# A change to a kernel

A Trainium2 kernel in raw Bass. Each change is traced through the code before it is run; then its result is given, and at the end why.

## The inputs

From the reference program:

~~~python
kernel_name = 'mk_vit_tower_postln_d2_tok_img512_r4_1fc5e0'
~~~

The reference program's inputs, by name, type and shape:

~~~text
x: float32 [32, 3, 96, 96]
L0_tok_W_main: float32 [64, 768]
L0_tok_b_main: float32 [64]
L0_tok_W_sx: float32 [16, 768]
L0_tok_b_sx: float32 [16]
L0_tok_W_sy: float32 [16, 768]
L0_tok_b_sy: float32 [16]
L0_tok_ln_g: float32 [128]
L0_tok_ln_b: float32 [128]
L0_attn_ke_w1: float32 [128, 128]
L0_attn_ke_b1: float32 [128]
L0_attn_ke_w2: float32 [128, 64]
L0_attn_ke_b2: float32 [64]
L0_attn_qe_w1: float32 [128, 128]
L0_attn_qe_b1: float32 [128]
L0_attn_qe_w2: float32 [128, 64]
L0_attn_qe_b2: float32 [64]
L0_attn_amp_w: float32 [128, 64]
L0_attn_amp_b: float32 [64]
L0_attn_v_w: float32 [128, 128]
L0_attn_v_b: float32 [128]
L0_attn_ln_g: float32 [128]
L0_attn_ln_b: float32 [128]
L0_attn_out_w: float32 [128, 128]
L0_attn_out_b: float32 [128]
L0_ffn_gamma: float32 [128]
L0_ffn_beta: float32 [128]
L0_ffn_Wd: float32 [64, 128, 128]
L0_ffn_spline_bases: float32 [64, 128, 16]
L0_ffn_spline_slopes: float32 [64, 128, 16]
L0_ffn_Wu: float32 [64, 128, 128]
L0_ffn_scale: float32 [64]
L1_attn_W_qkvb: float32 [1544, 128]
L1_attn_W_o: float32 [128, 512]
L1_attn_ln_g: float32 [128]
L1_attn_ln_b: float32 [128]
L1_ffn_gate_w: float32 [8, 128]
L1_ffn_w1: float32 [8, 512, 128]
L1_ffn_w2: float32 [8, 128, 512]
L1_ffn_w3: float32 [8, 512, 128]
L1_ffn_sw1: float32 [512, 128]
L1_ffn_sw2: float32 [128, 512]
~~~

## The kernel

This version passes the check below. Parts that the changes do not touch are left out, as marked.

~~~python
from contextlib import ExitStack
import concourse.bass as bass
from concourse import mybir
from concourse.alu_op_type import AluOpType as ALU
F32 = mybir.dt.float32
BF16 = mybir.dt.bfloat16
I32 = mybir.dt.int32
U8 = mybir.dt.uint8
ACT = mybir.ActivationFunctionType
X = mybir.AxisListType.X
D = 128
NIMG, NPATCH = 32, 36
TI = 11
PI = 3 * NPATCH
NI = TI * PI
NT = 9
N = NT * 128
IMG = 12 * 12
KF = 96
NBLK = (NIMG + 1) * IMG
# ... lines 21 to 23 left out
BELOW1 = 0.99999994
E0, E1 = 64, 8
# ... lines 26 to 37 stand in the diff
    at, o = {}, 0
    for n, w in CONST:
        at[n] = (o, o + w)
        o += w
    return at, o
CAT, NCONST = places()
def vit_kernel(nc, A, out, stop=99, dbg=None):
    with ExitStack() as ctx:
        def sb(name, shape, dt=F32):
            return ctx.enter_context(nc.sbuf_tensor(name, shape, dt))
        cst = sb("cst", [128, NCONST])
        C = {n: cst[:, a:b] for n, (a, b) in CAT.items()}
        rows = sb("rows", [128, len(ROWS) * 128])
        R = {n: rows[:, i * 128:(i + 1) * 128] for i, n in enumerate(ROWS)}
# ... lines 52 to 54 left out
        regA = sb("regA", [128, 2 * NBLK])
# ... lines 56 to 59 left out
        regW = sb("regW", [128, 2 * E0 * 128])
        wd, wu = regW[:, 0:E0 * 128], regW[:, E0 * 128:]
        W1 = E1 * INNER
        w1, w3, w2 = regW[:, 0:W1], regW[:, W1:2 * W1], regW[:, 2 * W1:3 * W1]
        sw1, sw2 = regW[:, 3 * W1:3 * W1 + INNER], regW[:, 3 * W1 + INNER:3 * W1 + 2 * INNER]
        gate = sb("gate", [128, E1])
        tokw = sb("tokw", [KF, 8 * 256])
# ... lines 67 to 73 stand in the diff
        mv = sb("mv", [128, TI, 2])
        rstd = sb("rstd", [128, TI])
        mhalf = sb("mhalf", [128, TI])
# ... lines 77 to 83 stand in the diff
        tsig8 = sb("tsig8", [128, E0], BF16)
        csigb = sb("csigb", [128, E0], BF16)
# ... lines 86 to 90 left out
        small = sb("small", [128, 16])
        srow = sb("srow", [128, E0])
# ... lines 93 to 100 stand in the diff
        def heads(t):
            return t[:, 0:NH * 128].rearrange("p (h f) -> p h f", h=NH)
# ... lines 103 to 107 left out
        rhs_v = regW[:, 15392:15904].rearrange("p (h e) -> p h e", h=NH)
        delta = B[0][:, 0:NH * 65].rearrange("p (h e) -> p h e", h=NH)
# ... lines 110 to 121 stand in the diff
        S = {}
        def sems(*names):
# ... lines 124 to 143 stand in the diff
        def done(eng, ins, name):
            post(ins, name)
            eng.wait_ge(S[name], count[name])
# ... lines 147 to 158 left out
        def _(sp):
# ... lines 160 to 175 left out
            sp.wait_ge(S["tok_ps"], 3)
# ... lines 177 to 183 stand in the diff
                for n, v in (("in_wd", 16), ("in_wu", 16), ("in_att", 16), ("in_tab", 32), ("in_qkv", 48)):
                    sp.wait_ge(S[n], v)
            if stop == 1:
                sp.wait_ge(S["h0_ready"], 1)
                sp.dma_start(dbg[0:PI, :], HA[0:PI, :, :].rearrange("p a b -> p (a b)")).then_inc(S["stored"], 16)
            elif stop == 2:
                sp.wait_ge(S["h1b_ready"], 3)
                sp.dma_start(dbg[:, 0:N], HB[:, 0:NT, :].rearrange("p a b -> p (a b)")).then_inc(S["stored"], 16)
            elif stop == 3:
                sp.wait_ge(S["h2_ready"], 1)
                sp.dma_start(dbg[:, 0:N], HA[:, 0:NT, :].rearrange("p a b -> p (a b)")).then_inc(S["stored"], 16)
            elif stop == 4:
                sp.wait_ge(S["h3_ready"], 1)
                sp.dma_start(dbg[:, 0:N], HB[:, 0:NT, :].rearrange("p a b -> p (a b)")).then_inc(S["stored"], 16)
# ... lines 198 to 202 left out
        def _(pe):
# ... lines 204 to 303 left out
            for t in range(NT):
                for i, w in enumerate((tsig8, csigb)):
# ... lines 306 to 312 stand in the diff
                        nc.tensor.matmul(ps[:, j * E:(j + 1) * E], trib[:] if i == j else oneb[:], oh[:, i, 0, 0:E],
                                         start=(i == 0), stop=(i == j))
                M = dup * E
                for i in range(NT):
                    last = nc.tensor.matmul(ps[0:M, 1024:1025], oh[:, i, 0:dup, 0:E], oneb[:, 0:1],
                                            start=(i == 0), stop=(i == NT - 1))
                post(last, "rank_ps")
                pe.wait_ge(S["cnt_ready"], r + 1)
                cnt = small[0:E, 0:1]
                tri = C["triS"][0:E, 0:E]
                for d in range(dup):
                    nc.tensor.matmul(ps[d * E:d * E + E, 1536:1537], tri, cnt, start=True, stop=True)
# ... lines 325 to 342 stand in the diff
                for j in range(NT):
                    last = nc.tensor.matmul(ps[:, 1536 + j * 128:1536 + (j + 1) * 128], pos[:, j:j + 1].to_broadcast([128, 128]),
                                            I, start=True, stop=True)
                post(last, "rows_ps")
            def sort(src, r):
                for j in range(NT):
                    n = r * 18 + j
                    if j == 0:
                        pe.wait_ge(S["posrow_ready"], r + 1)
                    pe.wait_ge(S["perm_made"], n + 1)
# ... lines 353 to 356 left out
            def zero_acc():
                for b, (s, e) in enumerate(TILES9):
                    nc.tensor.matmul(bank(5 + b, (e - s) * 128), zb[:, 0:128], zb[:, 0:(e - s) * 128], start=True, stop=False,
                                     skip_group_check=True)
            def unsort(src, r):
                zero_acc()
                for s_ in range(NT):
                    n = r * 18 + 9 + s_
                    pe.wait_ge(S["perm_made"], n + 1)
                    for i in range(NT):
                        last = nc.tensor.matmul(ps[:, 2560 + i * 128:2560 + (i + 1) * 128],
# ... lines 368 to 395 stand in the diff
            for g in range(GRID):
                for c in range(3):
# ... lines 398 to 406 left out
                    post(last, "tab_ps")
# ... lines 408 to 415 stand in the diff
            def l1_tile(j):
# ... lines 417 to 420 left out
                nc.tensor.transpose(ps[:, 1664:1792], xm[:, 0, :], I).then_inc(S["xT_ps"], 1)
# ... lines 422 to 424 left out
                nc.tensor.matmul(bank(3, NH), xm[:, 1, :], qkvw[:, 1536:1536 + NH], start=True, stop=True).then_inc(S["qkv_ps"], 1)
# ... lines 426 to 517 left out
            for c in range(4):
                for g in range(3):
# ... lines 520 to 522 left out
                    post(nc.tensor.matmul(ps[:, o:o + 384], sw1[:, c * 128:(c + 1) * 128], B[0][:, g * 384:(g + 1) * 384],
# ... lines 524 to 572 stand in the diff
            act.wait_ge(S["in_const"], 64)
            for c in range(3):
                act.wait_ge(S["tok_ps"], c + 1)
                post(nc.scalar.activation(B[1][:, c * CH:(c + 1) * CH], ps[:, 2 * c * 512:2 * c * 512 + CH], ACT.Identity,
                                          bias=Cc["tok_bias"]), "tok_own")
# ... lines 578 to 599 left out
            for g, (a, b) in enumerate(TILES4):
                o = consume(J["v"] + g)
                post(nc.scalar.activation(HB[0:PI, a:b, :], ps[0:PI, o:o + (b - a) * 128].rearrange("p (t d) -> p t d", d=128),
# ... lines 603 to 612 stand in the diff
            for g, (a, b) in enumerate(TILES4):
                o = consume(J["rnT"] + g)
                if g == 0:
                    act.wait_ge(S["job_used"], J["rnT"])
                    act.wait_ge(S["kq_ready"], 2)
                post(nc.scalar.activation(B[1][:, a * PI:b * PI], ps[:, o:o + (b - a) * PI], ACT.Identity,
                                          scale=Cc["ln_g"], bias=Cc["ln_b"]), "job_used")
# ... lines 620 to 635 left out
            for g, (a, b) in enumerate(TILES9):
                o = consume(J["z1T"] + g)
                post(nc.scalar.activation(sgT[:, a * 128:b * 128], ps[:, o:o + (b - a) * 128], ACT.Sign,
                                          scale=Cc["gamma"], bias=Cc["beta"]), "job_used")
# ... lines 640 to 648 stand in the diff
            act.wait_ge(S["pairs_ready"], 1)
# ... lines 650 to 659 stand in the diff
                def w(name, c):
                    act.wait_ge(S[name], j * PER[name] + c)
                w("xT_ps", 1)
                nc.scalar.activation(xm[:, 1, :], ps[:, 1664:1792], ACT.Copy).then_inc(S["xT_done"], 1)
# ... lines 664 to 668 left out
                nc.scalar.activation(relus[:, :, 66:130], qk, ACT.Relu, scale=-1.0).then_inc(S["relu_done"], 1)
                w("rv_done", 0)
                nc.scalar.activation(vals, ps[:, 1024:1536].rearrange("p (h e) -> p h e", h=NH), ACT.Copy)
                nc.scalar.activation(hsc[:, 0, :], bank(3, NH), ACT.Sigmoid).then_inc(S["vb_done"], 1)
# ... lines 673 to 689 left out
                nc.scalar.activation(B[1][:, 0:512], ps[:, 512:1024], ACT.Copy).then_inc(S["ot_done"], 1)
# ... lines 691 to 694 left out
            act.wait_ge(S["h3T_ps"], 1)
            post(nc.scalar.activation(B[0][:, 0:N], ps[:, 0:N], ACT.Copy), "h3T_ready")
            n = 0
            for c in range(4):
                for g in range(3):
                    act.wait_ge(S["s1_ps"], n + 1)
                    o = (6 + n % 2) * 512
                    post(nc.scalar.activation(gs[:, c * N + g * 384:c * N + (g + 1) * 384], ps[:, o:o + 384], ACT.Gelu), "s1_used")
# ... lines 703 to 741 stand in the diff
            nc.gpsimd.memset(zb[:], 0.0).then_inc(S["consts_made"], 1)
            nc.gpsimd.memset(oneb[:], 1.0).then_inc(S["consts_made"], 1)
# ... lines 744 to 749 stand in the diff
            pool.wait_ge(S["in_tab"], 32)
            done(pool, nc.gpsimd.tensor_copy(tab_hi, tab), "pool_step")
            done(pool, nc.gpsimd.tensor_tensor(tab, tab, tab_hi, ALU.subtract), "pool_step")
            nc.gpsimd.tensor_copy(tab_hi[E0:128, :], tab[E0:128, :])
            done(pool, nc.gpsimd.tensor_copy(tab_lo, tab[0:E0, :]), "pool_step")
            done(pool, nc.gpsimd.tensor_tensor(tab_lo, tab[0:E0, :], tab_lo, ALU.subtract), "tab_split")
            inv_sqrt(2, PI, TI)
            inv_sqrt(3, PI, TI)
# ... lines 758 to 763 stand in the diff
            def l1_tile(j):
                for h in range(2):
                    pool.wait_ge(S["nt_done"], j * PER["nt_done"] + h + 1)
                    nc.gpsimd.tensor_tensor(ww[:, 4 * h:4 * h + 4, :], C["ident"].unsqueeze(1).to_broadcast([128, 4, 128]),
                                            nt[:, 4 * h:4 * h + 4, :], ALU.subtract).then_inc(S["w_done"], 1)
            for j in range(NT):
                l1_tile(j)
# ... lines 771 to 776 stand in the diff
            def step(ins):
                done(dve, ins, "dve_step")
            def norm(src, dst, p, t, n, stats_done=False):
# ... lines 780 to 786 left out
                post(nc.vector.tensor_scalar(rstd[0:p, 0:t], mv[0:p, 0:t, 1], EPS, None, ALU.add), "var_ready")
                dve.wait_ge(S["rstd_ready"], n)
# ... lines 789 to 794 left out
            def affine(buf, p, t, g, b, name):
                step(nc.vector.tensor_tensor(buf[0:p, 0:t, :], buf[0:p, 0:t, :], over_tiles(g, p, t), ALU.mult))
# ... lines 797 to 803 stand in the diff
                far = ps[:, (2 * c + 1) * 512:(2 * c + 1) * 512 + CH]
# ... lines 805 to 821 left out
                return
# ... lines 823 to 835 stand in the diff
                n = J["score"] + g
# ... lines 837 to 841 left out
                dve.sem_inc(S["job_used"], 1)
# ... lines 843 to 883 left out
            step(nc.vector.tensor_tensor(oh[:, :, 0, :], key[:], kmax[:].unsqueeze(2).to_broadcast([128, NT, E0]), ALU.is_equal))
# ... lines 885 to 891 stand in the diff
                dve.wait_ge(S["start_ps"], r + 1)
                step(nc.vector.tensor_copy(small[0:M, 1:2], ps[0:M, 1536:1537]))
                step(nc.vector.tensor_tensor(small[0:M, 2:3], small[0:M, 1:2], small[0:M, 0:1], ALU.add))
                step(nc.vector.tensor_copy(srow[:, 0:E], ps[:, 2048:2048 + E]))
                step(nc.vector.tensor_tensor(rk[:, :, 0:E], ps[:, 0:NT * E].rearrange("p (t e) -> p t e", e=E),
# ... lines 897 to 931 stand in the diff
                    if n >= 2:
                        dve.wait_ge(S["perm_used"], n - 1)
                    post(nc.vector.tensor_scalar(B[1 + j % 2][:, 0:N], C["slot"], pos[:, j:j + 1], None, ALU.is_equal), "perm_made")
            def perm_from(r):
                for s_ in range(NT):
                    n = r * 18 + 9 + s_
# ... lines 938 to 957 stand in the diff
            step(nc.vector.tensor_copy(cell, u))
# ... lines 959 to 965 left out
            for g in range(GRID):
                m = masks[:, g % 2, :]
                step(nc.vector.tensor_scalar(m, u, float(g), None, ALU.is_ge))
                for c in range(3):
                    dve.wait_ge(S["tab_ps"], n + 1)
                    o = 1536 + (n % 2) * 1024
                    src = ps[:, o:o + 1024].rearrange("p (v n) -> p v n", v=2)[:, :, 0:384]
                    dst = picked[:, :, c * 384:(c + 1) * 384]
                    if g == 0:
                        ins = nc.vector.tensor_copy(dst, src)
                    else:
                        ins = nc.vector.copy_predicated(dst, m[:, c * 384:(c + 1) * 384].unsqueeze(1).to_broadcast([128, 2, 384]), src)
                    done(dve, ins, "tab_used")
# ... lines 979 to 985 stand in the diff
                last = nc.vector.tensor_scalar(HA[:, t, :], ps[:, 2560 + t * 128:2560 + (t + 1) * 128], scl[:, t:t + 1], None, ALU.mult)
# ... lines 987 to 992 left out
            def l1_tile(j):
# ... lines 994 to 996 left out
                def own(ins):
                    steps[0] += 1
                    ins.then_inc(S["l1_step"], 1)
# ... lines 1000 to 1082 left out
            done(dve, nc.vector.tensor_tensor(wtop[:], kmax[:], kmax[:], ALU.subtract), "top_ready")
            step(nc.vector.tensor_tensor(lg, lg, kmax[:].unsqueeze(2).to_broadcast([128, NT, E1]), ALU.is_equal))
            step(nc.vector.tensor_tensor(lg, lg, C["prefer"].unsqueeze(1).to_broadcast([128, NT, E1]), ALU.mult))
            step(nc.vector.tensor_reduce(kmax[:], lg, X, ALU.max))
            done(dve, nc.vector.tensor_tensor(oh[:, :, 0, 0:E1], lg, kmax[:].unsqueeze(2).to_broadcast([128, NT, E1]), ALU.is_equal), "oh_ready")
# ... lines 1088 to 1112 stand in the diff
                last = nc.vector.tensor_scalar(HA[:, t, :], ps[:, 2560 + t * 128:2560 + (t + 1) * 128], scl[:, t:t + 1], None, ALU.mult)
# ... lines 1114 to 1118 left out
def pack(a):
# ... lines 1120 to 1180 left out
    c["tile_end"] = np.broadcast_to(np.arange(1, 9) * 128, (128, 8))
    c["expert1"] = np.broadcast_to(np.arange(1, E0 + 1), (128, E0))
    c["invnorm"] = 1.0 / np.sqrt((np.arange(128) % NPATCH + 1) * 64.0)[:, None]
# ... lines 1184 to 1190 stand in the diff
    c["keybias"] = np.broadcast_to(-4096.0 * (e // 8) - e % 8, (128, E0))
# ... lines 1192 to 1205 left out
~~~

## The check

Each version is built for the chip and then run in the instruction-level simulator with its race detector on. The run must end, and the outputs must be finite and agree with the reference within bounds. A version can fail by a data race, a semaphore race, a deadlock, NaN or inf, wrong values, a read of memory that it has not written, or a refusal by the build. The simulator fills memory that was never written with NaN and refuses most reads of bytes that still belong to an earlier tile.

## Change 1, to the kernel above

~~~diff
--- before.py
+++ after.py
@@ -26,12 +26,13 @@
 GRID = 16
 NH, HD = 8, 64
 INNER = 512
-K0, K1 = E0 + NT - 1, E1 + NT - 1
+NOV = NT - 1
+GRP = 4
 TILES4 = [(0, 4), (4, 8), (8, 11)]
 TILES9 = [(0, 4), (4, 8), (8, 9)]
 CONST = [("ident", 128), ("maskimg", PI), ("maskN", 128), ("maskC", 128), ("maskS", 128), ("triS", 128), ("triI", 128),
-         ("slot", N), ("tile_end", 8), ("expert1", E0), ("invnorm", 1), ("sin_scale", 1), ("sin_bias", 1), ("kcol", 1),
-         ("slotcol", NT), ("keybias", E0), ("prefer", E1), ("ecol", 1), ("one", 1)]
+         ("slot", N), ("tile_end", 8), ("expert1", E0), ("invnorm", 1), ("sin_scale", 1), ("sin_bias", 1), ("kcol", 1), ("k128", 1),
+         ("slotcol", NT), ("keybias", E0), ("prefer", E1), ("one", 1)]
 ROWS = ["tok_g", "tok_b", "v_b", "out_b", "l1_g", "l1_b"]
 COLS = ["tok_bias", "ke_b1", "qe_b1", "ke_b2", "qe_b2", "amp_b", "ln_g", "ln_b", "gamma", "beta"]
 def places():
@@ -67,7 +68,7 @@
         attw = sb("attw", [128, 7 * 128])
         qkvw = sb("qkvw", [128, 3 * 512 + 8])
         wo = sb("wo", [128, 4 * 128])
-        B = [sb(f"B{i}", [128, NI]) for i in range(6)]
+        B = [sb(f"B{i}", [128, NI if i < 4 else N + 128]) for i in range(6)]
         HA = sb("HA", [128, TI, 128])
         HB = sb("HB", [128, TI, 128])
         stats = sb("stats", [128, TI, 6])
@@ -77,7 +78,6 @@
         zb = sb("zb", [128, 512], BF16)
         oneb = sb("oneb", [128, 128], BF16)
         trib = sb("trib", [128, 128], BF16)
-        ecolb = sb("ecolb", [128, 1], BF16)
         sgT = sb("sgT", [128, N], BF16)
         tsum = sb("tsum", [128, E0])
         csum = sb("csum", [128, 8])
@@ -93,8 +93,8 @@
         pos = sb("pos", [128, NT])
         ohs = sb("ohs", [128, N], BF16)
         k64 = sb("k64", [128, 6, E0])
-        erow = sb("erow", [128, K0])
-        offs = sb("offs", [128, 2, K0], I32)
+        offs = sb("offs", [128, E0 + NOV], I32)
+        ovx = sb("ovx", [128, NOV], I32)
         xm = sb("xm", [128, 4, 128])
         scl = sb("scl", [128, NT])
         masks = sb("masks", [128, 2, N], U8)
@@ -110,12 +110,13 @@
         resid = B[0][:, 520:520 + 512].rearrange("p (h e) -> p h e", h=NH)
         nt, ct, smm, nn, n2 = (heads(B[i]) for i in range(1, 6))
         ww, n2t = heads(sb("ww", [128, NH * 128])), heads(sb("n2t", [128, NH * 128]))
+        ov_wd, ov_wu = (t.rearrange("p h f -> p (h f)") for t in (ww, n2t))
         sums = sb("sums", [128, 16])
         hsc = sb("hsc", [128, 6, NH])
         gs = regA[:, 0:4 * N]
         sg = regA[:, 4608:5632].rearrange("p (u i) -> p u i", u=2)
         gg = regA[:, 5632:6656].rearrange("p (u i) -> p u i", u=2)
-        gT = regA[:, 6656:7680].rearrange("p (u i) -> p u i", u=2)
+        ov1 = regW[:, 13312:16384].rearrange("p (u w i) -> p u w i", u=2, w=3)
         ps = ctx.enter_context(nc.psum_tensor("ps", [128, 4096], F32))
         def bank(b, n=512, p=128):
             return ps[0:p, b * 512:b * 512 + n]
@@ -124,20 +125,29 @@
             for n in names:
                 S[n] = ctx.enter_context(nc.semaphore(n))
         sems("in_const", "in_tok", "in_blocks0", "in_blocks1", "in_blocks2", "in_wd", "in_wu", "in_att", "in_tab", "in_qkv", "in_ffn", "stored")
-        sems("dve_step", "act_step", "pool_step", "consts_made", "var_ready", "rstd_ready")
+        sems("dve_step", "act_step", "pool_step", "consts_made", "pads_zero", "var_ready", "rstd_ready")
         sems("tok_ps", "tok_own", "tok_used", "h0_ready", "job_ps", "job_used", "z0_ready", "phase_held", "kq_ready", "score_ready",
              "retr_ready", "h1_ready", "h1b_ready", "z1_ready", "dve_h1b", "tab_rest", "y_final", "sgT_ready", "sig_ready", "key_ps", "key_used")
         sems("oh_ready", "rank_ps", "cnt_ready", "start_ps", "route_cols", "rows_ps", "pair_cols", "pairs_ps", "pairs_ready",
-             "perm_made", "perm_used", "sorted_ps", "sorted_ready", "xm_ready", "xm_used",
-             "accs_copied", "hT_ps", "hn_ready", "posrow_ready")
+             "perm_made", "perm_used", "sorted_ps", "sorted_ready", "win_ps", "win_copied", "ov0_ready", "yT_ps",
+             "accs_copied", "hn_ready", "posrow_ready")
         sems("tab_split", "tab_ps", "tab_used", "mask_ready", "mask_used", "hs_ready", "h2_ready", "h2T_ready", "rows_used")
         sems("xst_ready", "qkv_ps", "relu_done", "vb_done", "prod_done", "ft_ps", "ft_done", "gram_ps", "nt_done", "cs_done",
              "n_ps", "n_done", "w_done", "n2_ps", "n2_done", "a_ps", "a_done", "n4_done", "x_ps", "x8_done", "e_ps",
              "d_done", "t_ps", "q_done", "o_ps", "o_done", "ot_ps", "ot_done", "y_ps", "y_done", "l1_step", "xT_ps", "xT_done", "rv_done")
         sems("h3_ready", "h3T_ready", "gate_ps", "s1_ps", "s1_used", "sh_ps", "up_ps", "silu_done", "up_used", "g_done",
-             "gT_ps", "gT_done", "y1_ps", "h3T_ps", "top_ready", "wtop_exp", "es_copied")
+             "y1_ps", "y1_copied", "ov1_ready", "ffn_wd_used", "h3T_ps", "top_ready", "wtop_exp", "es_copied")
         block = ctx.enter_context(nc.Block())
         count = {}
+        WG = (E0 + NOV) // GRP
+        def window_starts(eng, a, n):
+            return nc.values_load_multi_w_load_instructions(
+                offs[0:1, a:a + n], engines=[eng.engine], min_val=0, max_val=N,
+                skip_runtime_bounds_check_because="slots, from counts of the N tokens, or N for the padding")[1]
+        def late_weights(eng, a, n, top):
+            return nc.values_load_multi_w_load_instructions(
+                ovx[0:1, a:a + n], engines=[eng.engine], min_val=0, max_val=top,
+                skip_runtime_bounds_check_because="an expert's number times its width, zero for unused windows")[1]
         def post(ins, name):
             ins.then_inc(S[name], 1)
             count[name] = count.get(name, 0) + 1
@@ -177,7 +187,7 @@
             load(tab[0:E0, :], A["tab"], "in_tab")
             load(tab[E0:128, :], A["tab"], "in_tab")
             if stop > 3:
-                sp.wait_ge(S["xm_used"], 4 + 2 * K0)
+                sp.wait_ge(S["win_ps"], 2 * WG)
                 for dst, n in ((w1, "w1"), (w3, "w3"), (w2, "w2"), (sw1, "sw1"), (sw2, "sw2")):
                     load(dst, A[n], "in_ffn")
             if stop < 5:
@@ -306,7 +316,7 @@
                     last = nc.tensor.matmul(ps[:, t * E0:(t + 1) * E0], sgT[:, t * 128:(t + 1) * 128], w[:],
                                             start=(i == 0), stop=(i == 1))
             post(last, "key_ps")
-            def route(E, K, r, dup):
+            def route(E, r, dup):
                 pe.wait_ge(S["oh_ready"], r + 1)
                 for j in range(NT):
                     for i in range(j + 1):
@@ -325,18 +335,14 @@
                 post(nc.tensor.matmul(ps[:, 2048:2048 + E], cnt.to_broadcast([E, 128]), tri, start=True, stop=True), "start_ps")
                 pe.wait_ge(S["route_cols"], r + 1)
                 o = 2560
-                pairs, first = small[0:E, 6:7], small[0:E, 3:4]
-                nc.tensor.matmul(ps[0:K, o:o + E], pairs.to_broadcast([E, K]), C["triI"][0:E, 0:E], start=True, stop=True)
-                nc.tensor.matmul(ps[0:K, o + 64:o + 64 + E], pairs.to_broadcast([E, K]), tri, start=True, stop=True)
-                nc.tensor.matmul(ps[0:K, o + 128:o + 128 + E], first.to_broadcast([E, K]), I[0:E, 0:E], start=True, stop=True)
-                for g, (a, b) in enumerate(TILES9):
-                    last = nc.tensor.matmul(ps[:, g * 512:g * 512 + (b - a) * 128], ecolb[0:E, 0:1].to_broadcast([E, 128]),
-                                     ohs[0:E, a * 128:b * 128], start=True, stop=True)
-                post(last, "rows_ps")
+                late, late128, last_slot = small[0:E, 3:4], small[0:E, 4:5], small[0:E, 5:6]
+                nc.tensor.matmul(ps[0:NOV, o:o + E], late.to_broadcast([E, NOV]), C["triI"][0:E, 0:E], start=True, stop=True)
+                nc.tensor.matmul(ps[0:NOV, o + 64:o + 64 + E], late.to_broadcast([E, NOV]), tri, start=True, stop=True)
+                nc.tensor.matmul(ps[0:NOV, o + 128:o + 128 + E], last_slot.to_broadcast([E, NOV]), I[0:E, 0:E], start=True, stop=False)
+                post(nc.tensor.matmul(ps[0:NOV, o + 128:o + 128 + E], late128.to_broadcast([E, NOV]), tri, start=False, stop=True), "rows_ps")
                 pe.wait_ge(S["pair_cols"], r + 1)
-                for c in range(3):
-                    last = nc.tensor.matmul(ps[:, 3072 + c * 128:3072 + c * 128 + K],
-                                            small[0:K, 8 + c:9 + c].to_broadcast([K, 128]), I[0:K, 0:K],
+                for c in range(2):
+                    last = nc.tensor.matmul(ps[0:1, 3072 + c * 128:3072 + c * 128 + NOV], small[0:NOV, 9 + c:10 + c], I[0:NOV, 0:NOV],
                                             start=True, stop=True)
                 post(last, "pairs_ps")
                 pe.wait_ge(S["pairs_ready"], r + 1)
@@ -368,28 +374,29 @@
                                                 B[1 + n % 2][:, i * 128:(i + 1) * 128], src[:, s_, :],
                                                 start=False, stop=(s_ == NT - 1), skip_group_check=True)
                     post(last, "perm_used")
-            def pair_products(w, K, n0):
-                zero_acc()
-                with pe.Fori(0, K // 4) as quad:
-                    k = quad * 4
-                    for u in range(4):
-                        et = pe.value_load(offs[0:1, 0, bass.ds(k + u, 1)], min_val=0, max_val=(E0 - 1) * 128)
-                        tt = pe.value_load(offs[0:1, 1, bass.ds(k + u, 1)], min_val=0, max_val=(NT - 1) * 128)
-                        pe.wait_ge(S["xm_ready"], k + (n0 + u + 1))
-                        nc.tensor.matmul(ps[:, bass.ds(tt + 2560, 128)], xm[:, u, :], w[:, bass.ds(et, 128)],
-                                         start=False, stop=False, skip_group_check=True).then_inc(S["xm_used"], 1)
-            route(E0, K0, 0, 2)
+            def expert_windows(w, late, p):
+                for g in range(WG):
+                    at = window_starts(pe, g * GRP, GRP)
+                    if g >= 4 or p > 0:
+                        pe.wait_ge(S["win_copied"], p * WG + g - 3)
+                    if g * GRP == E0:
+                        pe.wait_ge(S["ov0_ready"], p + 1)
+                    for i in range(GRP):
+                        e = g * GRP + i
+                        wt = w[:, e * 128:(e + 1) * 128] if e < E0 else late[:, (e - E0) * 128:(e - E0 + 1) * 128]
+                        o = (g % 4) * 512 + i * 128
+                        last = nc.tensor.matmul(ps[:, o:o + 128], wt, B[4][:, bass.ds(at[i], 128)], start=True, stop=True)
+                    post(last, "win_ps")
+            def columns_to_rows(r):
+                for t in range(NT):
+                    last = nc.tensor.transpose(ps[:, 1536 + t * 128:1536 + (t + 1) * 128], B[5][:, t * 128:(t + 1) * 128], I)
+                post(last, "yT_ps")
+            route(E0, 0, 2)
             sort(HA, 0)
             pe.wait_ge(S["in_wd"], 16)
-            pe.wait_ge(S["pairs_ready"], 1)
             pe.wait_ge(S["sorted_ready"], 1)
-            pair_products(wd, K0, 0)
-            if stop == 2.5:
-                return
-            pe.wait_ge(S["accs_copied"], 1)
-            for t in range(NT):
-                last = nc.tensor.transpose(ps[:, 1536 + t * 128:1536 + (t + 1) * 128], HA[:, t, :], I)
-            post(last, "hT_ps")
+            pe.wait_ge(S["pads_zero"], 1)
+            expert_windows(wd, ov_wd, 0)
             pe.wait_ge(S["tab_split"], 1)
             pe.wait_ge(S["hn_ready"], 1)
             n = 0
@@ -408,8 +415,10 @@
                     n += 1
             pe.wait_ge(S["hs_ready"], 1)
             pe.wait_ge(S["in_wu"], 16)
-            pair_products(wu, K0, K0)
-            pe.wait_ge(S["accs_copied"], 2)
+            expert_windows(wu, ov_wu, 1)
+            pe.wait_ge(S["win_copied"], 2 * WG)
+            columns_to_rows(0)
+            pe.wait_ge(S["accs_copied"], 1)
             unsort(HA, 0)
             if stop == 3:
                 return
@@ -524,49 +533,45 @@
                                           start=True, stop=True), "s1_ps")
                     n += 1
             pe.wait_ge(S["s1_used"], 12)
-            route(E1, K1, 1, 1)
+            route(E1, 1, 1)
             sort(HB, 1)
             pe.wait_ge(S["sorted_ready"], 2)
-            zero_acc()
-            with pe.Fori(0, K1 // 4) as quad:
-                k = quad * 4
-                def up(u):
-                    et = pe.value_load(offs[0:1, 0, bass.ds(k + u, 1)], min_val=0, max_val=(E1 - 1) * INNER)
-                    o = (u % 2) * 1024
-                    pe.wait_ge(S["xm_ready"], k + (2 * K0 + u + 1))
-                    if u >= 2:
-                        pe.wait_ge(S["g_done"], k + (u - 1))
-                    else:
-                        pe.wait_ge(S["g_done"], k)
-                    nc.tensor.matmul(ps[:, o:o + 512], xm[:, u, :], w1[:, bass.ds(et, 512)], start=True, stop=True).then_inc(S["up_ps"], 1)
-                    nc.tensor.matmul(ps[:, o + 512:o + 1024], xm[:, u, :], w3[:, bass.ds(et, 512)], start=True, stop=True).then_inc(S["xm_used"], 1)
-                def down(u):
-                    et = pe.value_load(offs[0:1, 0, bass.ds(k + u, 1)], min_val=0, max_val=(E1 - 1) * INNER)
-                    tt = pe.value_load(offs[0:1, 1, bass.ds(k + u, 1)], min_val=0, max_val=(NT - 1) * 128)
-                    pe.wait_ge(S["g_done"], k + (u + 1))
-                    pe.wait_ge(S["gT_done"], k + u)
-                    for i in range(4):
-                        last = nc.tensor.transpose(ps[:, 2048 + i * 128:2048 + (i + 1) * 128], gg[:, u % 2, i * 128:(i + 1) * 128], I)
-                    last.then_inc(S["gT_ps"], 1)
-                    pe.wait_ge(S["gT_done"], k + (u + 1))
-                    for i in range(4):
-                        last = nc.tensor.matmul(ps[:, bass.ds(tt + 2560, 128)], gT[:, u % 2, i * 128:(i + 1) * 128],
-                                                w2[:, bass.ds(et + i * 128, 128)], start=False, stop=False, skip_group_check=True)
-                    last.then_inc(S["y1_ps"], 1)
-                up(0)
-                up(1)
-                down(0)
-                up(2)
-                down(1)
-                up(3)
-                down(2)
-                down(3)
+            def up(k):
+                if k % 4 == 0:
+                    starts[:] = window_starts(pe, k, 4)
+                if k >= 2:
+                    pe.wait_ge(S["g_done"], k - 1)
+                if k >= E1:
+                    pe.wait_ge(S["ov1_ready"], k - E1 + 1)
+                for v, w in enumerate((w1, w3)):
+                    for c in range(4):
+                        o = (k % 2) * 1024 + v * 512 + c * 128
+                        wt = w[:, k * INNER + c * 128:k * INNER + (c + 1) * 128] if k < E1 else ov1[:, k % 2, v, c * 128:(c + 1) * 128]
+                        last = nc.tensor.matmul(ps[:, o:o + 128], wt, B[4][:, bass.ds(starts[k % 4], 128)], start=True, stop=True)
+                post(last, "up_ps")
+            def down(k):
+                pe.wait_ge(S["g_done"], k + 1)
+                if k >= 2:
+                    pe.wait_ge(S["y1_copied"], k - 1)
+                for c in range(4):
+                    wt = w2[:, k * INNER + c * 128:k * INNER + (c + 1) * 128] if k < E1 else ov1[:, k % 2, 2, c * 128:(c + 1) * 128]
+                    last = nc.tensor.matmul(ps[:, 2048 + (k % 2) * 512:2176 + (k % 2) * 512], wt, gg[:, k % 2, c * 128:(c + 1) * 128],
+                                            start=(c == 0), stop=(c == 3))
+                post(last, "y1_ps")
+            starts = []
+            up(0)
+            for k in range(1, E1 + NOV):
+                up(k)
+                down(k - 1)
+            down(E1 + NOV - 1)
+            pe.wait_ge(S["y1_copied"], E1 + NOV)
+            columns_to_rows(1)
             for t in range(NT):
                 for c in range(4):
                     last = nc.tensor.matmul(ps[:, t * 128:(t + 1) * 128], gs[:, c * N + t * 128:c * N + (t + 1) * 128],
                                             sw2[:, c * 128:(c + 1) * 128], start=(c == 0), stop=(c == 3))
             post(last, "sh_ps")
-            pe.wait_ge(S["accs_copied"], 3)
+            pe.wait_ge(S["accs_copied"], 2)
             unsort(HA, 1)
         @block.scalar
         def _(act):
@@ -603,10 +608,10 @@
                                           ACT.Copy), "job_used")
             act.wait_ge(S["job_used"], J["v"] + 3)
             for i in range(2):
-                done(act, nc.scalar.activation(B[3 + i][0:64, :], B[3 + i][0:64, :], ACT.Abs), "act_step")
+                done(act, nc.scalar.activation(B[3 + i][0:64, 0:NI], B[3 + i][0:64, 0:NI], ACT.Abs), "act_step")
                 act.wait_ge(S["phase_held"], i + 1)
-                done(act, nc.scalar.activation(B[3 + i][:], B[3 + i][:], ACT.Sin, bias=C["sin_bias"], scale=C["sin_scale"]), "act_step")
-            done(act, nc.scalar.activation(B[1][:], B[5][:], ACT.Abs), "act_step")
+                done(act, nc.scalar.activation(B[3 + i][:, 0:NI], B[3 + i][:, 0:NI], ACT.Sin, bias=C["sin_bias"], scale=C["sin_scale"]), "act_step")
+            done(act, nc.scalar.activation(B[1][:], B[5][:, 0:NI], ACT.Abs), "act_step")
             done(act, nc.scalar.activation(B[1][:], B[1][:], ACT.Exp, scale=-1.0), "act_step")
             done(act, nc.scalar.activation(B[1][:], B[1][:], ACT.Ln, bias=C["one"]), "act_step")
             assert count["act_step"] == 7
@@ -640,9 +645,17 @@
             def posrow(r):
                 act.wait_ge(S["rows_ps"], 2 * r + 2)
                 post(nc.scalar.activation(B[3][:, 0:N], ps[:, 1536:1536 + N], ACT.Copy), "posrow_ready")
-            def rows_out(dst, pairs):
-                act.wait_ge(S["xm_used"], 4 + pairs)
-                post(nc.scalar.activation(dst[:, 0:NT, :], ps[:, 2560:2560 + N].rearrange("p (t d) -> p t d", d=128), ACT.Copy),
+            def copy_windows(p):
+                for g in range(WG):
+                    at = window_starts(act, g * GRP, GRP)
+                    act.wait_ge(S["win_ps"], p * WG + g + 1)
+                    for i in range(GRP):
+                        o = (g % 4) * 512 + i * 128
+                        last = nc.scalar.activation(B[5][:, bass.ds(at[i], 128)], ps[:, o:o + 128], ACT.Copy)
+                    post(last, "win_copied")
+            def rows_out(r):
+                act.wait_ge(S["yT_ps"], r + 1)
+                post(nc.scalar.activation(HA[:, 0:NT, :], ps[:, 1536:1536 + N].rearrange("p (t d) -> p t d", d=128), ACT.Copy),
                      "accs_copied")
             posrow(0)
             act.wait_ge(S["perm_used"], 9)
@@ -650,10 +663,12 @@
             post(nc.scalar.activation(B[4][:, 0:N].rearrange("p (g n) -> p g n", g=3),
                                       ps[:, 1536:3072].rearrange("p (g n) -> p g n", g=3)[:, :, 0:384], ACT.Identity,
                                       scale=Cc["gamma"], bias=Cc["beta"]), "sorted_ready")
-            rows_out(HA, K0)
-            act.wait_ge(S["hT_ps"], 1)
-            done(act, nc.scalar.activation(B[5][:, 0:N], ps[:, 1536:1536 + N], ACT.Sigmoid), "hn_ready")
-            rows_out(HA, 2 * K0)
+            copy_windows(0)
+            act.wait_ge(S["win_copied"], WG)
+            done(act, nc.scalar.activation(B[5][:, 0:N], B[5][:, 0:N], ACT.Sigmoid), "hn_ready")
+            act.wait_ge(S["hs_ready"], 1)
+            copy_windows(1)
+            rows_out(0)
             if stop == 3:
                 return
             def l1_tile(j):
@@ -703,39 +718,28 @@
                     n += 1
             act.wait_ge(S["top_ready"], 1)
             post(nc.scalar.activation(wtop[:], wtop[:], ACT.Exp), "wtop_exp")
-            act.wait_ge(S["rows_ps"], 3)
-            act.wait_ge(S["pairs_ready"], 2)
-            post(nc.scalar.activation(B[5][:, 0:N], ps[:, 0:N], ACT.Copy), "es_copied")
             posrow(1)
             act.wait_ge(S["perm_used"], 27)
             post(nc.scalar.activation(B[4][:, 0:N].rearrange("p (g n) -> p g n", g=3),
                                       ps[:, 1536:3072].rearrange("p (g n) -> p g n", g=3)[:, :, 0:384], ACT.Copy), "sorted_ready")
-            with act.Fori(0, K1 // 4) as quad:
-                k = quad * 4
-                def silu(u):
-                    act.wait_ge(S["up_ps"], k + (u + 1))
-                    if u >= 2:
-                        act.wait_ge(S["g_done"], k + (u - 1))
-                    else:
-                        act.wait_ge(S["g_done"], k)
-                    nc.scalar.activation(sg[:, u % 2, :], ps[:, (u % 2) * 1024:(u % 2) * 1024 + 512], ACT.Silu).then_inc(S["silu_done"], 1)
-                def turned(u):
-                    act.wait_ge(S["gT_ps"], k + (u + 1))
-                    if u >= 2:
-                        act.wait_ge(S["y1_ps"], k + (u - 1))
-                    else:
-                        act.wait_ge(S["y1_ps"], k)
-                    nc.scalar.activation(gT[:, u % 2, :], ps[:, 2048:2560], ACT.Copy).then_inc(S["gT_done"], 1)
-                silu(0)
-                silu(1)
-                turned(0)
-                silu(2)
-                turned(1)
-                silu(3)
-                turned(2)
-                turned(3)
-            act.wait_ge(S["y1_ps"], K1)
-            post(nc.scalar.activation(HA[:, 0:NT, :], ps[:, 2560:2560 + N].rearrange("p (t d) -> p t d", d=128), ACT.Copy), "accs_copied")
+            starts = []
+            def silu(k):
+                act.wait_ge(S["up_ps"], k + 1)
+                if k >= 2:
+                    act.wait_ge(S["g_done"], k - 1)
+                post(nc.scalar.activation(sg[:, k % 2, :], ps[:, (k % 2) * 1024:(k % 2) * 1024 + 512], ACT.Silu), "silu_done")
+            def result(k):
+                if k % 4 == 0:
+                    starts[:] = window_starts(act, k, 4)
+                act.wait_ge(S["y1_ps"], k + 1)
+                post(nc.scalar.activation(B[5][:, bass.ds(starts[k % 4], 128)], ps[:, 2048 + (k % 2) * 512:2176 + (k % 2) * 512],
+                                          ACT.Copy), "y1_copied")
+            silu(0)
+            for k in range(1, E1 + NOV):
+                silu(k)
+                result(k - 1)
+            result(E1 + NOV - 1)
+            rows_out(1)
         @block.gpsimd
         def _(pool):
             done(pool, nc.gpsimd.memset(mhalf[:], -0.5), "pool_step")
@@ -744,6 +748,7 @@
             def inv_sqrt(n, p, t):
                 pool.wait_ge(S["var_ready"], n)
                 post(nc.gpsimd.tensor_tensor(rstd[0:p, 0:t], rstd[0:p, 0:t], mhalf[0:p, 0:t], ALU.pow), "rstd_ready")
+            nc.gpsimd.memset(B[4][:, NI:], 0.0).then_inc(S["pads_zero"], 1)
             inv_sqrt(1, PI, TI)
             if stop == 1:
                 return
@@ -758,6 +763,14 @@
             if stop == 2:
                 return
             inv_sqrt(4, 128, NT)
+            pool.wait_ge(S["in_wd"], 16)
+            pool.wait_ge(S["in_wu"], 16)
+            pool.wait_ge(S["pairs_ready"], 1)
+            at = late_weights(pool, 0, NOV, (E0 - 1) * 128)
+            for w, dst in ((wd, ov_wd), (wu, ov_wu)):
+                for i in range(NOV):
+                    last = nc.gpsimd.tensor_copy(dst[:, i * 128:(i + 1) * 128], w[:, bass.ds(at[i], 128)])
+                post(last, "ov0_ready")
             inv_sqrt(5, 128, NT)
             if stop == 3:
                 return
@@ -771,6 +784,14 @@
             inv_sqrt(6, 128, NT)
             inv_sqrt(7, 128, NT)
             if stop > 4:
+                pool.wait_ge(S["pairs_ready"], 2)
+                at = late_weights(pool, 0, NOV, (E1 - 1) * INNER)
+                for k in range(NOV):
+                    if k >= 2:
+                        pool.wait_ge(S["y1_ps"], E1 + k - 1)
+                    for v, w in enumerate((w1, w3, w2)):
+                        last = nc.gpsimd.tensor_copy(ov1[:, k % 2, v, :], w[:, bass.ds(at[k], INNER)])
+                    post(last, "ov1_ready")
                 inv_sqrt(8, 128, NT)
         @block.vector
         def _(dve):
@@ -797,7 +818,6 @@
                 done(dve, nc.vector.tensor_tensor(buf[0:p, 0:t, :], buf[0:p, 0:t, :], over_tiles(b, p, t), ALU.add), name)
             dve.wait_ge(S["in_const"], 64)
             nc.vector.tensor_copy(trib[:], C["triS"]).then_inc(S["consts_made"], 1)
-            nc.vector.tensor_copy(ecolb[:], C["ecol"]).then_inc(S["consts_made"], 1)
             for c in range(3):
                 dve.wait_ge(S["tok_own"], c + 1)
                 own = B[1][:, c * CH:(c + 1) * CH]
@@ -823,13 +843,13 @@
             def phase(i):
                 dve.wait_ge(S["job_used"], J["w2k"] + 3 * i + 3)
                 b = B[3 + i]
-                done(dve, nc.vector.tensor_scalar(b[64:128, :], b[64:128, :], BELOW1, -BELOW1, ALU.min, ALU.max), "phase_held")
+                done(dve, nc.vector.tensor_scalar(b[64:128, 0:NI], b[64:128, 0:NI], BELOW1, -BELOW1, ALU.min, ALU.max), "phase_held")
             phase(0)
             phase(1)
             dve.wait_ge(S["act_step"], 7)
-            step(nc.vector.scalar_tensor_tensor(B[1][:], B[5][:], 0.0, B[1][:], ALU.max, ALU.add))
+            step(nc.vector.scalar_tensor_tensor(B[1][:], B[5][:, 0:NI], 0.0, B[1][:], ALU.max, ALU.add))
             for i in range(2):
-                done(dve, nc.vector.scalar_tensor_tensor(B[3 + i][:], B[1][:], 0.1, B[3 + i][:], ALU.add, ALU.mult), "kq_ready")
+                done(dve, nc.vector.scalar_tensor_tensor(B[3 + i][:, 0:NI], B[1][:], 0.1, B[3 + i][:, 0:NI], ALU.add, ALU.mult), "kq_ready")
             dve.wait_ge(S["job_used"], J["v"] + 3)
             done(dve, nc.vector.tensor_tensor(HB[0:PI, :, :], HB[0:PI, :, :], over_tiles(R["v_b"], PI, TI), ALU.add), "z0_ready")
             for g, (a, b) in enumerate(TILES4):
@@ -885,7 +905,7 @@
             done(dve, nc.vector.tensor_copy(oh[:, :, 1, :], oh[:, :, 0, :]), "oh_ready")
             step(nc.vector.tensor_tensor(key[:], oh[:, :, 0, :], scale_row[:].unsqueeze(1).to_broadcast([128, NT, E0]), ALU.mult))
             step(nc.vector.tensor_reduce(scl[:], key[:], X, ALU.add))
-            def route(E, K, r, dup, weight):
+            def route(E, r, dup, weight):
                 M = dup * E
                 dve.wait_ge(S["rank_ps"], r + 1)
                 done(dve, nc.vector.tensor_copy(small[0:M, 0:1], ps[0:M, 1024:1025]), "cnt_ready")
@@ -897,35 +917,31 @@
                                              srow[:, 0:E].unsqueeze(1).to_broadcast([128, NT, E]), ALU.add))
                 step(nc.vector.tensor_tensor(rk[:, :, 0:E], rk[:, :, 0:E], oh[:, :, 0, 0:E], ALU.mult))
                 step(nc.vector.tensor_reduce(pos[:], rk[:, :, 0:E], X, ALU.add))
-                step(nc.vector.tensor_scalar(k64[0:E, 0, 0:8], C["tile_end"][0:E, :], small[0:E, 1:2], None, ALU.is_le, ALU.add,
+                step(nc.vector.tensor_scalar(k64[0:E, 0, 0:8], C["tile_end"][0:E, :], small[0:E, 0:1], None, ALU.is_lt, ALU.add,
                                              accum_out=small[0:E, 3:4]))
-                step(nc.vector.tensor_scalar(k64[0:E, 0, 0:8], C["tile_end"][0:E, :], small[0:E, 2:3], None, ALU.is_lt, ALU.add,
-                                             accum_out=small[0:E, 4:5]))
-                step(nc.vector.tensor_scalar(small[0:E, 5:6], small[0:E, 0:1], 0.0, None, ALU.is_gt))
-                step(nc.vector.tensor_scalar(small[0:E, 6:7], small[0:E, 4:5], small[0:E, 3:4], 1.0, ALU.subtract, ALU.add))
-                step(nc.vector.tensor_tensor(small[0:E, 6:7], small[0:E, 6:7], small[0:E, 5:6], ALU.mult))
+                step(nc.vector.tensor_scalar(small[0:E, 4:5], small[0:E, 3:4], 128.0, None, ALU.mult))
+                step(nc.vector.tensor_scalar(small[0:E, 5:6], small[0:E, 2:3], -128.0, None, ALU.add))
                 step(nc.vector.tensor_scalar(ohs[0:M, :], C["slot"][0:M, :], small[0:M, 1:2], None, ALU.is_ge))
                 done(dve, nc.vector.scalar_tensor_tensor(ohs[0:M, :], C["slot"][0:M, :], small[0:M, 2:3], ohs[0:M, :],
                                                          ALU.is_lt, ALU.mult), "route_cols")
                 dve.wait_ge(S["rows_ps"], 2 * r + 1)
-                kc = C["kcol"][0:K, :]
+                kc = C["kcol"][0:NOV, :]
                 o = 2560
-                step(nc.vector.tensor_scalar(k64[0:K, 0, 0:E], ps[0:K, o:o + E], kc, None, ALU.is_le))
-                step(nc.vector.tensor_copy(k64[0:K, 1, 0:E], ps[0:K, o + 64:o + 64 + E]))
-                step(nc.vector.scalar_tensor_tensor(k64[0:K, 0, 0:E], k64[0:K, 1, 0:E], kc, k64[0:K, 0, 0:E], ALU.is_le, ALU.subtract))
-                step(nc.vector.tensor_tensor(k64[0:K, 1, 0:E], ps[0:K, o + 128:o + 128 + E], k64[0:K, 1, 0:E], ALU.subtract))
-                step(nc.vector.scalar_tensor_tensor(k64[0:K, 2, 0:E], k64[0:K, 1, 0:E], kc, k64[0:K, 0, 0:E], ALU.add, ALU.mult,
-                                                    accum_out=small[0:K, 11:12]))
-                step(nc.vector.scalar_tensor_tensor(k64[0:K, 3, 0:E], C["expert1"][0:K, 0:E], 1.0, k64[0:K, 0, 0:E], ALU.mult, ALU.mult,
-                                                    accum_out=small[0:K, 12:13]))
-                step(nc.vector.tensor_scalar(small[0:K, 8:9], small[0:K, 12:13], 1.0, None, ALU.subtract))
-                step(nc.vector.tensor_scalar(small[0:K, 9:10], small[0:K, 8:9], 0.0, float(weight), ALU.max, ALU.mult))
-                done(dve, nc.vector.tensor_scalar(small[0:K, 10:11], small[0:K, 11:12], 128.0, None, ALU.mult), "pair_cols")
+                in_k = k64[0:NOV, 0, 0:E]
+                step(nc.vector.tensor_scalar(in_k, ps[0:NOV, o:o + E], kc, None, ALU.is_le))
+                step(nc.vector.scalar_tensor_tensor(in_k, ps[0:NOV, o + 64:o + 64 + E], kc, in_k, ALU.is_le, ALU.subtract))
+                step(nc.vector.scalar_tensor_tensor(k64[0:NOV, 1, 0:E], ps[0:NOV, o + 128:o + 128 + E], C["k128"][0:NOV, :], in_k,
+                                                    ALU.subtract, ALU.mult, accum_out=small[0:NOV, 11:12]))
+                step(nc.vector.scalar_tensor_tensor(k64[0:NOV, 2, 0:E], C["expert1"][0:NOV, 0:E], 1.0, in_k, ALU.mult, ALU.mult,
+                                                    accum_out=small[0:NOV, 12:13]))
+                step(nc.vector.tensor_scalar(small[0:NOV, 8:9], small[0:NOV, 12:13], 0.0, float(N), ALU.is_equal, ALU.mult))
+                step(nc.vector.tensor_tensor(small[0:NOV, 10:11], small[0:NOV, 11:12], small[0:NOV, 8:9], ALU.add))
+                step(nc.vector.tensor_scalar(small[0:NOV, 8:9], small[0:NOV, 12:13], 1.0, 0.0, ALU.subtract, ALU.max))
+                done(dve, nc.vector.tensor_scalar(small[0:NOV, 9:10], small[0:NOV, 8:9], float(weight), None, ALU.mult), "pair_cols")
                 dve.wait_ge(S["pairs_ps"], r + 1)
-                step(nc.vector.tensor_copy(erow[:, 0:K], ps[:, 3072:3072 + K]))
-                for c in range(2):
-                    last = nc.vector.tensor_copy(offs[0:1, c, 0:K], ps[0:1, 3200 + c * 128:3200 + c * 128 + K])
-                done(dve, last, "pairs_ready")
+                nc.vector.tensor_copy(offs[0:1, 0:E], srow[0:1, 0:E])
+                nc.vector.tensor_copy(offs[0:1, E:E + NOV], ps[0:1, 3200:3200 + NOV])
+                done(dve, nc.vector.tensor_copy(ovx[0:1, :], ps[0:1, 3072:3072 + NOV]), "pairs_ready")
             def perm_to(r):
                 for j in range(NT):
                     n = r * 18 + j
@@ -938,20 +954,8 @@
                     dve.wait_ge(S["perm_used"], n - 1)
                     post(nc.vector.tensor_scalar(B[1 + n % 2][:, 0:N], B[3][:, 0:N], C["slotcol"][:, s_:s_ + 1], None,
                                                  ALU.is_equal), "perm_made")
-            def masked_pairs(src, K, n0):
-                with dve.Fori(0, K // 4) as quad:
-                    k = quad * 4
-                    for u in range(4):
-                        dve.wait_ge(S["xm_used"], k + (n0 + u))
-                        tt = dve.value_load(offs[0:1, 1, bass.ds(k + u, 1)], min_val=0, max_val=(NT - 1) * 128)
-                        nc.vector.scalar_tensor_tensor(xm[:, u, :], ps[:, bass.ds(tt, 128)], erow[:, bass.ds(k + u, 1)],
-                                                       src[:, bass.ds(tt, 128)], ALU.is_equal, ALU.mult).then_inc(S["xm_ready"], 1)
-            route(E0, K0, 0, 2, 128)
+            route(E0, 0, 2, 128)
             perm_to(0)
-            dve.wait_ge(S["sorted_ready"], 1)
-            dve.sem_inc(S["xm_used"], 4)
-            dve.wait_ge(S["pairs_ready"], 1)
-            masked_pairs(B[4], K0, 1)
             dve.wait_ge(S["hn_ready"], 1)
             u, lp, cell, fl = B[5][:, 0:N], B[4][:, 0:N], B[0][:, 0:N].bitcast(I32), B[1][:, 0:N]
             step(nc.vector.tensor_scalar(u, u, float(GRID), None, ALU.mult))
@@ -979,7 +983,6 @@
                     n += 1
             step(nc.vector.tensor_tensor(lp, lp, picked[:, 1, :], ALU.mult))
             done(dve, nc.vector.tensor_tensor(lp, lp, picked[:, 0, :], ALU.add), "hs_ready")
-            masked_pairs(B[4], K0, 1 + K0)
             perm_from(0)
             dve.wait_ge(S["perm_used"], 18)
             for t in range(NT):
@@ -1088,25 +1091,14 @@
             dve.wait_ge(S["wtop_exp"], 1)
             step(nc.vector.reciprocal(scl[:], wtop[:]))
             step(nc.vector.tensor_tensor(scl[:], scl[:], wtop[:], ALU.mult))
-            route(E1, K1, 1, 1, INNER)
+            route(E1, 1, 1, INNER)
             perm_to(1)
-            dve.wait_ge(S["sorted_ready"], 2)
-            dve.wait_ge(S["es_copied"], 1)
-            with dve.Fori(0, K1 // 4) as quad:
-                k = quad * 4
-                for u in range(4):
-                    dve.wait_ge(S["xm_used"], k + (2 * K0 + 1 + u))
-                    tt = dve.value_load(offs[0:1, 1, bass.ds(k + u, 1)], min_val=0, max_val=(NT - 1) * 128)
-                    nc.vector.scalar_tensor_tensor(xm[:, u, :], B[5][:, bass.ds(tt, 128)], erow[:, bass.ds(k + u, 1)],
-                                                   B[4][:, bass.ds(tt, 128)], ALU.is_equal, ALU.mult).then_inc(S["xm_ready"], 1)
-                for u in range(4):
-                    dve.wait_ge(S["silu_done"], k + (u + 1))
-                    dve.wait_ge(S["xm_used"], k + (2 * K0 + 4 + u + 1))
-                    if u >= 2:
-                        dve.wait_ge(S["gT_ps"], k + (u - 1))
-                    else:
-                        dve.wait_ge(S["gT_ps"], k)
-                    nc.vector.tensor_tensor(gg[:, u % 2, :], ps[:, (u % 2) * 1024 + 512:(u % 2) * 1024 + 1024], sg[:, u % 2, :], ALU.mult).then_inc(S["g_done"], 1)
+            for k in range(E1 + NOV):
+                dve.wait_ge(S["silu_done"], k + 1)
+                if k >= 2:
+                    dve.wait_ge(S["y1_ps"], k - 1)
+                post(nc.vector.tensor_tensor(gg[:, k % 2, :], ps[:, (k % 2) * 1024 + 512:(k % 2) * 1024 + 1024], sg[:, k % 2, :],
+                                             ALU.mult), "g_done")
             perm_from(1)
             dve.wait_ge(S["perm_used"], 36)
             for t in range(NT):
@@ -1184,7 +1176,7 @@
     c["sin_scale"] = np.where(i < 64, -PI32, PI32)
     c["sin_bias"] = np.where(i < 64, PI32 / 2, 0.0)
     c["kcol"] = i
-    c["ecol"] = i
+    c["k128"] = i * 128
     c["one"] = i * 0 + 1
     c["slotcol"] = np.arange(NT)[None, :] * 128 + i
     e = np.arange(E0)
~~~

### Trace

1. The hunks in order.
- Constants: `K0, K1` give way to `NOV = 8`, `GRP = 4`; `k128` replaces `ecol`.
- `B[4]`, `B[5]` widen from 1188 to 1280 columns; `ecolb`, `erow` go; `offs` is [128, 72], `ovx` is new.
- `ov_wd, ov_wu` alias `ww`, `n2t`; `ov1` takes `regW[:, 13312:16384]`; `gT` goes.
- Semaphores: `pads_zero`, `win_ps`, `win_copied`, `ov0_ready`, `yT_ps`, `y1_copied`, `ov1_ready`, `ffn_wd_used` come; `WG = 18`; two register loaders.
- SP: the FFN loads wait for `win_ps` 36.
- PE: `route` on `NOV` rows, `expert_windows` (banks 0-3), `columns_to_rows` (banks 3-5), unrolled `up`/`down` (banks 0-5).
- ACT: `0:NI` slices, `copy_windows`, `rows_out`, in-place Sigmoid, `silu`/`result`.
- Pool: pad memset, copies into `ov_wd`, `ov_wu`, `ov1`.
- DVE: the `ecolb` copy goes, `0:NI` slices, new window arithmetic, `masked_pairs` goes, new `gg` loop.
- `pack`: `k128`.

2. `consts_made`. The printed increments were `zb`, `oneb`, `trib`, `ecolb`, four in all; three remain. No hunk changes a wait on `consts_made`. Does a wait for 4 survive? Lines are left out, so this cannot be settled from the page. The `tsig8` and `csigb` tiles are also made in lines left out.

3. Window arithmetic. Take an expert with count 300, start 0. `late` counts `tile_end < 300`, giving 2; `last_slot` is 172. `in_k` is (exclusive ≤ k) minus (inclusive ≤ k), one for k = 0, 1. The start is `last_slot + 128*excl - 128*k`: 172, then 44. Windows 0..127, 172..299, 44..171 cover the expert and stay inside it. The late windows total at most 8, since counts sum to 1152. An unused k gets start N = 1152 and weight offset 0. A main window that overruns its expert is overwritten by later experts, copied in ascending order. The values hold.

4. Pad reads. The largest window is `B[4][:, 1152:1280]`. Columns 1188..1279 come from `memset(B[4][:, NI:], 0.0)`, met by `pe.wait_ge(S["pads_zero"], 1)`. Columns 1152..1187 were last written by the DVE `kq_ready` instruction on `0:NI`, which covers all partitions. `B[5][:, 1152:1280]` is written only; `columns_to_rows` reads 0..1151. Nothing unwritten is read here.

5. PE against ACT in `expert_windows`, p = 0. Groups 0..3 write banks 0..3 with no `win_copied` wait. Bank 0-1 held the rank sums, read by DVE before `route_cols`; bank 3 held the sort result, released by `sorted_ready` 1. Group 4 waits `win_copied` 1, the copy of group 0 from bank 0. Group 16 waits for 13 and `ov0_ready` 1. For p = 1, group 0 waits for 15, which is group 14, while bank 0 was last read by group 16. Is that short? `pe.wait_ge(S["hn_ready"], 1)` comes earlier, and `hn_ready` follows `act.wait_ge(S["win_copied"], WG)`, so all 18 copies are done. Bank 3's `tab` readers finish before `hs_ready`. Group 17 waits for 32, group 13 of p = 1, bank 1: the right bank.

6. ACT writes into `B[5]`. `copy_windows` issues four `activation(B[5][:, bass.ds(at[i], 128)], ...)` with one `post` on the last and no wait on ACT's own semaphore. With 64 experts over 1152 tokens the starts are about 18 apart, so window i and i+1 share about 110 columns, and step 3 depends on the later write landing last. The Trainium skill, "PSUM — Partial Sum Buffer", states the ScalarE queue is strict FIFO, which concerns issue. On completion order of two ScalarE writes the Trainium skill does not say. Across groups: group g ≥ 4 follows group g-4 through PE only, so groups g-1 and g are unordered by semaphores too. This write-after-write pair is ordered by no printed line. The passing code does issue ACT neighbours without waits, but those write disjoint bytes, so it settles nothing. The suspicion stays open as a possible race.

7. Pool copies for layer 0. They wait on `in_wd`, `in_wu`, `pairs_ready` 1, and write disjoint column blocks of `ww`, `n2t`. `ov0_ready` is posted on the last of eight; each Q7 core handles its own partitions in sequence, so the last copy covers the others. They stand between `inv_sqrt(4)` and `inv_sqrt(5)`; `var_ready` 5 comes after unsort, so no cycle. Does the SP load into `regW` overrun the pool reads of `wu`? `win_ps` 36 follows group 16's wait on `ov0_ready` 2, which closes it. `l1_tile`'s write of `ww` comes after `inv_sqrt(5)`, hence after all PE reads.

8. Pool copies for layer 1. They read `w1, w3, w2` at dynamic offsets after `pairs_ready` 2 only; there is no pool wait on `in_ffn`. PE reads `sw1` before `route(E1, 1, 1)`, so an `in_ffn` wait on PE should precede `rank_ps` 2 and hence `pairs_ready` 2; that wait is in lines left out. `ov1` spans 13312..16383; `sw2` ends at 12288 + 1024 = 13312, so no overlap. `rhs_v` at 15392 overlaps, but attention is finished by then. k = 2 waits `y1_ps` 9, `down(8)`, the last reader of slot 0. PE order is `up(8)`, `down(7)`, `up(9)`, `down(8)`, `up(10)`: `up(10)` needs `ov1_ready` 3, available after `down(8)`. No cycle.

9. `offs` and `ovx`. DVE writes `offs[0:1, 0:E]` and `offs[0:1, E:E+NOV]` without increments, then `done(... ovx ..., "pairs_ready")`. The three writes are disjoint and one increment on the last DVE instruction publishes them, as the removed `last` form did. PE waits `pairs_ready` inside `route`; ACT has `act.wait_ge(S["pairs_ready"], 1)` for r = 0. For r = 1 the wait `pairs_ready` 2 on ACT is removed, but `posrow(1)` waits `rows_ps` 4, posted by PE after its own `pairs_ready` wait. The rewrite of `offs` in round 1 follows register loads long past. `ps[0:1, 3072]` is c = 0, column 9, the weight offset; 3200 is column 10, the start. Both match.

10. FFN loop. `up(k)` waits `g_done` k-1, releasing banks of k-2 from both ACT and DVE. DVE's `gg` for k waits `silu_done` k+1, after `up_ps` k+1, so the `w3` bank is complete. `up(0)`, `up(1)` touch bank 3 after `sorted_ready` 2. `down(k)` uses banks 4 and 5, with `y1_copied` k-1 for reuse. Consecutive `result` writes into `B[5]` overlap whenever an expert holds under 128 tokens or a late window follows, and unused windows all write 1152..1279. `result(k)` follows `result(k-2)` via PE but not `result(k-1)`: the same open pair as step 6. `columns_to_rows(1)` waits `y1_copied` 16; the shared matmuls use banks 0-2 while ACT reads 3-5; `zero_acc` on bank 5 follows `accs_copied` 2.

11. Removed waits. `accs_copied` now counts 1 and 2, matching PE. The `hn_ready` Sigmoid follows its own wait. `copy_windows(1)` overwrites `u` only after `hs_ready`. The `stop == 2.5` return is unused. The register loaders, eight values at once on Pool, rest on builder behaviour not printed.

12. Weighing. Arithmetic, banks and cross-engine counts close on printed lines, except for the `in_ffn` wait of step 8. The `consts_made` count and the loaders are undecided by printed code. The first open access is the overlapping ACT writes to `B[5]` in `copy_windows(0)`: back-to-back instructions on one in-order queue, write after write, no read between. The measured same-engine hazard in the Trainium skill, "VectorE: DVE Perf Modes", is read-after-write, and the reads here are guarded by `act.wait_ge(S["win_copied"], WG)` and `pe.wait_ge(S["win_copied"], 2 * WG)`. No printed line closes the write pair itself, yet the result depends on its order on every input, and this kernel often guards same-engine overlaps with `done`. The forecast is a data race reported there, first met in group 0, with a pass the close alternative.

Verdict before the run: it fails with a data race (chance of passing: 42 in 100).

### Result

The version failed with a data race.

~~~text
RaceCondition: Single-core race (core 0)
WRITE(B5) without proper synchronization with prior op WRITE(B5) which is Activation instruction #52, but this WRITE is only synchronized with Activation instructions through #51.
Prior Instruction I-4628 : ACT Activation out=[dt.float32@B5_set:R[Activation_tmp_4626][[1280, 128], [1, 128]]] in=[dt.float32@ps_set:[[4096, 128], [1, 128]], 0, 1, 0] func=ActivationFunctionType.Copy 
Current Instruction I-4633 : ACT Activation out=[dt.float32@B5_set:R[Activation_tmp_4631][[1280, 128], [1, 128]]] in=[dt.float32@ps_set+128:[[4096, 128], [1, 128]], 0, 1, 0] func=ActivationFunctionType.Copy 
~~~

## Trying a fix

Steps 6 and 10 found it. I-4633, window 1 of group 0 in copy_windows, writes over B5 columns of I-4628, window 0, Activation instruction #52, while synchronized only through #51. Each copy must complete before the next, group boundaries included; result needs the same for "y1_copied".

~~~diff
--- before.py
+++ after.py
@@ -652,6 +652,6 @@
                     for i in range(GRP):
                         o = (g % 4) * 512 + i * 128
-                        last = nc.scalar.activation(B[5][:, bass.ds(at[i], 128)], ps[:, o:o + 128], ACT.Copy)
-                    post(last, "win_copied")
+                        done(act, nc.scalar.activation(B[5][:, bass.ds(at[i], 128)], ps[:, o:o + 128], ACT.Copy),
+                             "act_step" if i < GRP - 1 else "win_copied")
             def rows_out(r):
                 act.wait_ge(S["yT_ps"], r + 1)
@@ -733,5 +733,5 @@
                     starts[:] = window_starts(act, k, 4)
                 act.wait_ge(S["y1_ps"], k + 1)
-                post(nc.scalar.activation(B[5][:, bass.ds(starts[k % 4], 128)], ps[:, 2048 + (k % 2) * 512:2176 + (k % 2) * 512],
+                done(act, nc.scalar.activation(B[5][:, bass.ds(starts[k % 4], 128)], ps[:, 2048 + (k % 2) * 512:2176 + (k % 2) * 512],
                                           ACT.Copy), "y1_copied")
             silu(0)
~~~

Every write into B5 by copy_windows and result is now followed by a wait on its own increment, so overlapping windows land in order. win_copied still rises once per group and y1_copied once per window, so PE's counts hold. The extra act_step increments come after the printed wait for 7 and its assertion. The waits add no cycle, since each copy already has its input. A second fault in the later window code or a left-out line is the remaining risk. Chance of passing: 82 in 100.

The patched version passed the check.

The pass confirms that waiting for each copy in `copy_windows` and `result` clears the race in the simulator; the patched version was not run on a chip. The patch cures the fault. It also orders successive ACT copies whose windows are disjoint, and it leaves `act.wait_ge(S["win_copied"], WG)` redundant. The `result` hunk was not tested alone, and the failing run had stopped in `copy_windows`.

## Why change 1 failed

The deciding rule comes from the message: a write must be synchronized with the prior write to the same bytes even when ACT issues both. Before the change PE accumulated the products in PSUM, and one ACT instruction copied out each accumulated set (`rows_out` in layer 0), so no two copies of one set overlapped.

Harm on a chip is unclear: the Trainium skill, "PSUM — Partial Sum Buffer", calls the ScalarE queue strict FIFO, but queue order alone does not show in which order two overlapping writes land.

The trace in hindsight. Step 6 decided it, and its 18 apart and 110 shared recount correctly. Step 10 saw the same pair in `result`, which the patched version also orders.

Step 4's "`B[5][:, 1152:1280]` is written only" is too broad, since the earlier `ACT.Abs` reads `B[5][:, 0:NI]`, which takes in columns 1152..1187; its conclusion about the new reads is not affected. Step 10's "or a late window follows" is false as a general claim: the late windows of step 3, 172..299 and 44..171, are consecutive and share no byte. Its "whenever an expert holds under 128 tokens" fails for the last expert: with 100 tokens its main window is 1052..1179, and a late window at 172..299 that follows shares no byte with it. Step 10 also says that `up(0)` and `up(1)` touch bank 3, but only `up(1)` does; `up(0)` writes banks 0 and 1. Step 12's "on every input" is too broad as well: with all 1152 tokens in expert 0, the main window is 0..127, the late windows fill 128..1151, and all other windows start at 1152, outside the columns read later.

Steps 2, 8 and 11 rested on left-out lines or the builder; the patched version leaves `consts_made`, the Pool reads without `in_ffn` and the loaders unchanged, which settles them for the simulator.

To carry over. When a change makes one engine other than PE write fixed-width windows at register-held offsets into one tensor, check whether a window can overlap one written earlier, and whether the engine waits for the completion of that earlier write before it issues the later one; one increment on the last write of a group orders readers, not the writes among themselves.
